# A change to a kernel

A Trainium2 kernel in Tile. Each change is traced through the code before it is run; then its result is given, and at the end why.

## The reference

~~~python
import numpy as np
import jax
import jax.numpy as jnp
def _softmax(x, axis=-1):
    return jax.nn.softmax(x, axis=axis)
def _gelu(x):
    return jax.nn.gelu(x, approximate=True)
def _silu(x):
    return jax.nn.silu(x)
def _sigmoid(x):
    return jax.nn.sigmoid(x)
def _layernorm(x, axis=-1, eps=1e-05):
    m = jnp.mean(x, axis=axis, keepdims=True)
    v = jnp.var(x, axis=axis, keepdims=True)
    return (x - m) / jnp.sqrt(v + eps)
def _scatter_add(tgt, idx, src, axis=0):
    return tgt.at[idx].add(src)
def _segment_sum(src, seg, n):
    return jax.ops.segment_sum(src, seg, n)
kernel_name = 'mk_gnn_ffn_d1_gnn_r8_933d51'
def setup_inputs(seed: int=0):
    np.random.seed(seed)
    _w = jnp.asarray
    def _rec_inputs():
        import jax
        import jax.numpy as jnp
        _gk = jax.random.key(seed)
        x = -8.776e-05 + 1 * jax.random.normal(jax.random.fold_in(_gk, 1), (1250, 512), jnp.float32)
        src = jax.random.randint(jax.random.fold_in(_gk, 2), (20000,), 0, 1250, jnp.int32)
        dst = jax.random.randint(jax.random.fold_in(_gk, 3), (20000,), 0, 1250, jnp.int32)
        _o = jnp.argsort(dst, stable=True)
        src = src[_o]
        dst = dst[_o]
        return (x, src, dst)
    x, src, dst = _rec_inputs()
    def _L0_gnn_setup():
        import jax, jax.numpy as jnp
        import numpy as np
        N_NODES = 1250
        N_EDGES = 20000
        D_IN = 512
        D_OUT = 512
        LEAKY_SLOPE = 0.01
        EPS = 1e-12
        key = jax.random.key(seed)
        k1, k2, k3, k4, k5, k6 = jax.random.split(key, 6)
        x = jax.random.normal(k1, (N_NODES, D_IN), dtype=jnp.float32)
        src = jax.random.randint(k2, (N_EDGES,), 0, N_NODES, dtype=jnp.int64)
        dst = jax.random.randint(k3, (N_EDGES,), 0, N_NODES, dtype=jnp.int64)
        scale = 1.0 / np.sqrt(D_IN)
        W_self = jax.random.normal(k4, (D_IN, D_OUT), dtype=jnp.float32) * scale
        W_neigh = jax.random.normal(k5, (D_IN, D_OUT), dtype=jnp.float32) * scale
        b = jax.random.normal(k6, (D_OUT,), dtype=jnp.float32) * scale
        return {'x': x, 'src': src, 'dst': dst, 'W_self': W_self, 'W_neigh': W_neigh, 'b': b}
    _L0_gnn_all = _L0_gnn_setup()
    _L0_gnn_in = {k: v for k, v in _L0_gnn_all.items() if k in ('W_self', 'W_neigh', 'b')}
    del _L0_gnn_all
    def _L0_ffn_setup():
        import jax, jax.numpy as jnp
        import numpy as np
        DIM = 512
        FFN_DIM = 1408
        GROUP = 128
        EPS = 1e-05
        def _quantize_weight(w, group_size):
            o, i = w.shape
            wg = w.reshape(o, i // group_size, group_size)
            scale = jnp.mean(jnp.abs(wg), axis=-1, keepdims=True) + EPS
            wq = jnp.clip(jnp.round(wg / scale), -1.0, 1.0) * scale
            return wq.reshape(o, i)
        def _bitlinear(x, w, group_size=GROUP):
            wq = w + jax.lax.stop_gradient(_quantize_weight(w, group_size) - w)
            return jnp.einsum('bsd,fd->bsf', x, wq)
        key = jax.random.key(seed)
        k_x, k_g, k_u, k_d = jax.random.split(key, 4)
        x = jax.random.normal(k_x, (8, 512, DIM), dtype=jnp.float32)
        sd_in = 1.0 / np.sqrt(DIM)
        sd_ffn = 1.0 / np.sqrt(FFN_DIM)
        w_gate = jax.random.normal(k_g, (FFN_DIM, DIM), dtype=jnp.float32) * sd_in
        w_up = jax.random.normal(k_u, (FFN_DIM, DIM), dtype=jnp.float32) * sd_in
        w_down = jax.random.normal(k_d, (DIM, FFN_DIM), dtype=jnp.float32) * sd_ffn
        return {'x': x, 'w_gate': w_gate, 'w_up': w_up, 'w_down': w_down}
    _L0_ffn_all = _L0_ffn_setup()
    _L0_ffn_in = {k: v for k, v in _L0_ffn_all.items() if k in ('w_gate', 'w_up', 'w_down')}
    del _L0_ffn_all
    return {'x': x, 'src': src, 'dst': dst, 'L0_gnn_W_self': _L0_gnn_in['W_self'], 'L0_gnn_W_neigh': _L0_gnn_in['W_neigh'], 'L0_gnn_b': _L0_gnn_in['b'], 'L0_ffn_w_gate': _L0_ffn_in['w_gate'], 'L0_ffn_w_up': _L0_ffn_in['w_up'], 'L0_ffn_w_down': _L0_ffn_in['w_down']}
def reference(x, src, dst, L0_gnn_W_self, L0_gnn_W_neigh, L0_gnn_b, L0_ffn_w_gate, L0_ffn_w_up, L0_ffn_w_down):
    import jax
    import jax.numpy as jnp
    def _L0_gnn_ref(x, src, dst, W_self, W_neigh, b):
        import jax, jax.numpy as jnp
        import numpy as np
        N_NODES = 1250
        N_EDGES = 20000
        D_IN = 512
        D_OUT = 512
        LEAKY_SLOPE = 0.01
        EPS = 1e-12
        msg_sum = jax.ops.segment_sum(x[src], dst, num_segments=N_NODES)
        deg = jax.ops.segment_sum(jnp.ones((src.shape[0],), x.dtype), dst, num_segments=N_NODES)
        neigh = msg_sum / jnp.maximum(deg, 1.0)[:, None]
        h = x @ W_self + neigh @ W_neigh + b
        h = jnp.where(h >= 0, h, LEAKY_SLOPE * h)
        norm = jnp.sqrt(jnp.sum(h * h, axis=1, keepdims=True))
        return h / jnp.maximum(norm, EPS)
    def _L0_ffn_ref(x, w_gate, w_up, w_down):
        import jax, jax.numpy as jnp
        import numpy as np
        DIM = 512
        FFN_DIM = 1408
        GROUP = 128
        EPS = 1e-05
        def _quantize_weight(w, group_size):
            o, i = w.shape
            wg = w.reshape(o, i // group_size, group_size)
            scale = jnp.mean(jnp.abs(wg), axis=-1, keepdims=True) + EPS
            wq = jnp.clip(jnp.round(wg / scale), -1.0, 1.0) * scale
            return wq.reshape(o, i)
        def _bitlinear(x, w, group_size=GROUP):
            wq = w + jax.lax.stop_gradient(_quantize_weight(w, group_size) - w)
            return jnp.einsum('bsd,fd->bsf', x, wq)
        gate = _bitlinear(x, w_gate)
        up = _bitlinear(x, w_up)
        h = jax.nn.silu(gate) * up
        return _bitlinear(h, w_down)
    x = x + _L0_gnn_ref(_layernorm(x, axis=-1), src, dst, L0_gnn_W_self, L0_gnn_W_neigh, L0_gnn_b)
    x = x + _L0_ffn_ref(_layernorm(x, axis=-1)[None], L0_ffn_w_gate, L0_ffn_w_up, L0_ffn_w_down)[0]
    return x
_drawn_inputs = setup_inputs
def setup_inputs(seed=0):
    import zlib
    import numpy as np
    out = dict(_drawn_inputs(seed))
    spreads = {}
    factors = {'L0_gnn_W_neigh': 5.211, 'L0_gnn_b': 8.0}
    for name, (base, spread) in spreads.items():
        noise = np.random.default_rng([zlib.crc32(name.encode()), seed]).standard_normal(out[name].shape)
        drawn = base * np.exp(spread * noise) if base else spread * noise
        out[name] = jnp.asarray(drawn.astype(out[name].dtype))
    for name, factor in factors.items():
        out[name] = (out[name] * factor).astype(out[name].dtype)
    return out
~~~

## The kernel

This version passes the check below.

~~~python
from contextlib import ExitStack
import concourse.bass as bass
import concourse.tile as tile
from concourse import mybir
from concourse._compat import with_exitstack
from concourse.masks import make_identity
F32 = mybir.dt.float32
F32R = mybir.dt.float32r
FP16 = mybir.dt.float16
BF16 = mybir.dt.bfloat16
I32 = mybir.dt.int32
AF = mybir.ActivationFunctionType
ALU = mybir.AluOpType
AX = mybir.AxisListType
PSUM = bass.MemoryType.PSUM
P = 128
N = 1250
E = 20000
D = 512
F = 1408
KC = D // P
FC = F // P
NT = (N + P - 1) // P
ROWS = [min(P, N - j * P) for j in range(NT)]
NG = NT // 2
RUN = [17] * (NT - 1) + [13]
EC = (E + P - 1) // P
EPAD = E + P * max(RUN)
NONE = 4096
XS = 1024.0
GBUF = 8
OC = 6
PRIO = 1500
BLOCKS = ((0, 4), (4, 8), (8, 11))
def merged(*streams):
    steps = []
    for n, (s, a, b) in enumerate(streams):
        total, at = sum(c for c, _ in s) or 1.0, 0.0
        for i, (c, f) in enumerate(s):
            steps.append((a + (b - a) * at / total, n, i, c, f))
            at += c
    return [(c, f) for _, _, _, c, f in sorted(steps, key=lambda t: t[:3])]
@with_exitstack
def gnn_ffn(ctx, tc, x, edges, dst_t, w_self, w_neigh, b, w_gate, w_up, w_down, out):
    nc = tc.nc
    V, S, T, G = nc.vector, nc.scalar, nc.tensor, nc.gpsimd
    one = ctx.enter_context(tc.tile_pool(name="one", bufs=1))
    dram = ctx.enter_context(tc.tile_pool(name="dram", bufs=1, space=bass.MemoryType.DRAM))
    w16 = ctx.enter_context(tc.tile_pool(name="w16", bufs=3))
    h4 = ctx.enter_context(tc.tile_pool(name="h4", bufs=8))
    t2 = ctx.enter_context(tc.tile_pool(name="t2", bufs=4))
    q1 = ctx.enter_context(tc.tile_pool(name="q1", bufs=2))
    gp = ctx.enter_context(tc.tile_pool(name="gp", bufs=GBUF))
    ohp = ctx.enter_context(tc.tile_pool(name="ohp", bufs=4))
    x1p = ctx.enter_context(tc.tile_pool(name="x1p", bufs=4))
    xtp = ctx.enter_context(tc.tile_pool(name="xtp", bufs=2))
    f1 = ctx.enter_context(tc.tile_pool(name="f1", bufs=4))
    sm = ctx.enter_context(tc.tile_pool(name="sm", bufs=4))
    ps = ctx.enter_context(tc.tile_pool(name="ps", bufs=8, space=PSUM))
    def t2k(tag="t2k"):
        return t2.tile([P, D], F32, name=tag, tag=tag, bufs=4)
    def raw2():
        return t2.tile([P, 2, D], F32, name="raw", tag="raw", bufs=3)
    def bank(shape, dt=F32, tag="mm"):
        bufs = {"mm": 2, "gate": 3, "agg": 2, "sm": 1}[tag]
        return ps.tile(shape, dt, name="bank_" + tag, tag=tag, bufs=bufs)
    LN_E = G
    LNS = ((0,), (1, 2, 3), tuple(range(4, NT)))
    SUMS = [V, S] * 6
    CMPS = [V] * FC
    TS = [G] * 3 + [V] * 8
    SCALES = [S, V] * 6
    D_SUM = V
    warm = one.tile([P, 1], F32, name="warm")
    V.memset(warm, 0.0)
    S.activation(warm, warm, AF.Silu)
    dst_i = f1.tile([P, EC], I32, name="dst_i", tag="a")
    identf = one.tile([P, P], F32, name="identf")
    make_identity(nc, identf)
    ident16 = one.tile([P, P], FP16, name="ident16")
    V.tensor_copy(ident16, identf)
    iota_i = f1.tile([P, P], I32, name="iota_i", tag="a")
    G.iota(iota_i, pattern=[[1, P]], base=0, channel_multiplier=0)
    iota16 = one.tile([P, P, OC], FP16, name="iota16")
    V.tensor_copy(iota16, iota_i[:, :, None].to_broadcast([P, P, OC]))
    run_i = one.tile([P, 2], I32, name="run_i")
    G.iota(run_i[:, 0:1], pattern=[[0, 1]], base=0, channel_multiplier=RUN[0])
    G.iota(run_i[:, 1:2], pattern=[[0, 1]], base=0, channel_multiplier=RUN[-1])
    run_f = one.tile([P, 2], F32, name="run_f")
    V.tensor_copy(run_f, run_i)
    ones_f = one.tile([P, P], F32, name="ones_f")
    V.memset(ones_f, 1.0)
    ones16 = one.tile([P, 1], FP16, name="ones16")
    V.memset(ones16, 1.0)
    bias_b = one.tile([P, D], F32, name="bias_b")
    def rsqrt(v, n, e=V):
        bufs = 4 if n <= 2 else 1
        r = sm.tile([P, n], F32, name="rs_r", tag=f"rs_r{n}", bufs=bufs)
        t = sm.tile([P, n], F32, name="rs_t", tag=f"rs_t{n}", bufs=bufs)
        u = sm.tile([P, n], F32, name="rs_u", tag=f"rs_u{n}", bufs=bufs)
        V.tensor_scalar(r.bitcast(I32), v.bitcast(I32), -0.5, float(0x5F3759DF), ALU.mult, ALU.add)
        e.tensor_tensor(t, r, r, ALU.mult)
        e.tensor_tensor(t, t, v, ALU.mult)
        e.tensor_scalar(u, t, 0.375, -1.25, ALU.mult, ALU.add)
        e.tensor_tensor(u, u, t, ALU.mult)
        if e is V:
            V.scalar_tensor_tensor(r, u, 1.875, r, ALU.add, ALU.mult)
        else:
            e.tensor_scalar(u, u, 1.875, None, ALU.add)
            e.tensor_tensor(r, u, r, ALU.mult)
        e.tensor_tensor(t, r, r, ALU.mult)
        e.tensor_tensor(t, t, v, ALU.mult)
        e.tensor_scalar(t, t, -0.5, 1.5, ALU.mult, ALU.add)
        e.tensor_tensor(r, r, t, ALU.mult)
        return r
    def stats(mv, xt):
        st = sm.tile([P, 6], F32, name="bn_st", tag="bn_st")
        V.bn_stats(st, xt)
        V.bn_aggr(mv, st)
    def split_r(dst_hi, dst_lo, src, lo_engine=None):
        S.activation(dst_hi, src, AF.Copy)
        (lo_engine or V).tensor_tensor(dst_lo, src, dst_hi.bitcast(F32), ALU.subtract)
    def load_x(j, tag):
        r = ROWS[j]
        pool = {"x1": x1p, "g": gp, "rl": t2}[tag]
        xt = pool.tile([P, D], F32, name=tag, tag=tag)
        if r < P:
            G.memset(xt, 0.0)
        nc.sync.dma_start(xt[:r], x[j * P:j * P + r, :])
        return xt
    deg = one.tile([P, NT], F32, name="deg")
    ed, dl = [], []
    def windows():
        dst_f = f1.tile([P, EC], F32, name="dst_f", tag="a")
        V.tensor_copy(dst_f, dst_i)
        below = one.tile([P, NT], F32, name="below")
        V.memset(below[:, 0:1], 0.0)
        junk = f1.tile([P, EC], F32, name="junk", tag="a")
        for j in range(1, NT):
            V.tensor_scalar(junk, dst_f, float(j * P), None, ALU.is_lt, ALU.add, accum_out=below[:, j:j + 1])
        start_ps = bank([P, NT])
        T.matmul(start_ps, ones_f, below, start=True, stop=True)
        start_i = one.tile([P, NT], I32, name="start_i")
        V.tensor_scalar(start_i[:, 0:NT - 1], start_ps[:, 0:NT - 1], run_f[:, 0:1], None, ALU.add)
        V.tensor_scalar(start_i[:, NT - 1:NT], start_ps[:, NT - 1:NT], run_f[:, 1:2], None, ALU.add)
        for j in range(NT):
            e = one.tile([P, RUN[j], 2], I32, name=f"ed{j}")
            G.indirect_dma_start(
                out=e.rearrange("p r c -> p (r c)"), out_offset=None, in_=edges,
                in_offset=bass.IndirectOffsetOnAxis(ap=start_i[:, j:j + 1], axis=0))
            ed.append(e)
    def local_dst(j):
        d_ = one.tile([P, RUN[j]], FP16, name=f"dl{j}")
        V.tensor_scalar(d_, ed[j][:, :, 1], float(-j * P), None, ALU.add)
        dl.append(d_)
    def load_gnn(w):
        raws = []
        for k in range(0, KC, 2):
            raw = raw2()
            nc.sync.dma_start(raw, w[k * P:(k + 2) * P, :].rearrange("(k p) d -> p k d", p=P))
            raws.append(raw)
        return raws
    wns = w16.tile([P, 2, KC, 2, D], FP16, name="wns", tag="w16")
    wsc = one.tile([P, 2], F32, name="wsc")
    wun = one.tile([P, 2], F32, name="wun")
    def split_gnn(i, raws, ex):
        ssq = sm.tile([P, 2], F32, name="ssq", tag="ssq")
        for h, raw in enumerate(raws):
            S.activation(wns[:, i, 2 * h:2 * h + 2, 0, :].bitcast(BF16), raw, AF.Square, accum_out=ssq[:, h:h + 1])
        f2 = bank([P, 1])
        for h in range(2):
            T.matmul(f2, ones_f, ssq[:, h:h + 1], start=(h == 0), stop=(h == 1))
        c, ic = wsc[:, i:i + 1], wun[:, i:i + 1]
        V.tensor_scalar(c.bitcast(I32), f2.bitcast(I32), -0.5, float(0x5F3759DF + (13 << 23)), ALU.mult, ALU.add)
        V.tensor_scalar(c.bitcast(I32), c.bitcast(I32), 0x7F800000, None, ALU.bitwise_and)
        V.tensor_scalar(ic.bitcast(I32), c.bitcast(I32), -1.0, float((254 + ex) << 23), ALU.mult, ALU.add)
        for h, raw in enumerate(raws):
            hi, lo = (wns[:, i, 2 * h:2 * h + 2, q, :] for q in range(2))
            S.activation(hi, raw, AF.Copy, scale=c)
            V.scalar_tensor_tensor(lo, raw, c, hi, ALU.mult, ALU.subtract)
        return [wns[:, i, k] for k in range(KC)]
    table = dram.tile([NT * P, 2 * D], FP16, name="table")
    base_d = dram.tile([NT * P, D], F32, name="base_d")
    def mm3(acc, xh, xl, wts, ks, last):
        for k in ks:
            T.matmul(acc, xh(k), wts[k][:, 0, :], start=(k == 0), stop=False)
        for k in ks:
            T.matmul(acc, xl(k), wts[k][:, 0, :], start=False, stop=False)
        for k in ks:
            T.matmul(acc, xh(k), wts[k][:, 1, :], start=False, stop=(k == last))
    def transpose4(src, tag):
        tp = bank([P, KC, P], tag=tag)
        for k in range(KC):
            T.transpose(tp[:, k, :], src[:, k * P:(k + 1) * P], identf)
        return tp
    xnt = {}
    def ln1(js, xts):
        n = len(js)
        mv = sm.tile([P, n, 2], F32, name="l_mv", tag=f"l_mv{n}", bufs=1)
        v = sm.tile([P, n], F32, name="l_v", tag=f"l_v{n}", bufs=1)
        for i in range(n):
            stats(mv[:, i, :], xts[i])
        V.tensor_scalar(v, mv[:, :, 1], 1e-5, None, ALU.add)
        rs = rsqrt(v, n, LN_E)
        LN_E.tensor_scalar(rs, rs, XS, None, ALU.mult)
        for i, j in enumerate(js):
            xn = t2k()
            V.tensor_scalar(xn, xts[i], mv[:, i, 0:1], rs[:, i:i + 1], ALU.subtract, ALU.mult)
            yield j, xn
    def xn_t(j, xn):
        tp = transpose4(xn, "agg")
        if j % 2 == 0:
            pair = h4.tile([P, 2, 2, KC, P], FP16, name="xh", tag="h4")
            xnt[j], xnt[j + 1] = pair[:, 0], pair[:, 1]
        xh = xnt[j]
        S.activation(xh[:, 0], tp, AF.Copy)
        V.tensor_tensor(xh[:, 1], tp, xh[:, 0], ALU.subtract)
    def product(j, wts):
        xh = xnt[j]
        y = bank([P, D], tag="gate")
        mm3(y, lambda k: xh[:, 0, k, :], lambda k: xh[:, 1, k, :], wts, range(KC), KC - 1)
        return y
    def neigh_part(j, wts):
        y = product(j, wts)
        yt = t2.tile([P, 2 * D], FP16, name="yt", tag="rl")
        a = S.activation(yt[:, 0:D], y, AF.Copy, scale=2.0 ** -12)
        v = V.scalar_tensor_tensor(yt[:, D:2 * D], y, 2.0 ** -12, yt[:, 0:D], ALU.mult, ALU.subtract)
        nc.sync.dma_start(table[j * P:(j + 1) * P, :], yt)
        return a.ins, v.ins
    kept = {}
    def self_part(j, wts):
        acc = product(j, wts)
        bt = t2k("rl" if j < 2 else "t2k")
        V.scalar_tensor_tensor(bt, acc, wun[:, 1:2], bias_b, ALU.mult, ALU.add)
        nc.sync.dma_start(base_d[j * P:(j + 1) * P, :], bt)
        kept[j] = bt
    wgt = one.tile([P, KC, F], FP16, name="wgt")
    wut = one.tile([P, 6, F], FP16, name="wut")
    s_all = one.tile([P, FC, 4, 2], F32, name="s_all")
    th_all = one.tile([P, FC, 8], F32, name="th_all")
    sg = one.tile([P, FC, KC], F32, name="sg")
    su = one.tile([P, FC, 2], F32, name="su")
    rf = one.tile([P, FC, 6], FP16, name="rf")
    rs_all = one.tile([P, FC, 6], F32, name="rs_all")
    wdt = []
    raws = {}
    junk16 = one.tile([P, P], BF16, name="junk16")
    def group_sums(raw, n, s, engine):
        if engine is S:
            for g in range(n):
                S.activation(junk16, raw[:, g], AF.Abs, accum_out=s[:, g:g + 1])
        else:
            V.tensor_reduce(s, raw, AX.X, ALU.add, apply_absolute_value=True)
    def grouped(raw):
        return raw.rearrange("p w (g i) -> p (w g) i", i=P)
    def sums(f, engine):
        group_sums(grouped(raws[f]), 2 * KC, s_all[:, f].rearrange("p a b -> p (a b)"), engine)
    def scales(f0, f1_):
        n = f1_ - f0
        s, th = s_all[:, f0:f1_], th_all[:, f0:f1_]
        sf = s.rearrange("p f a b -> p (f a b)")
        V.tensor_scalar(sf, sf, 1.0 / P, 1e-5, ALU.mult, ALU.add)
        V.tensor_scalar(th.rearrange("p f k -> p (f k)"), sf, 0.5, None, ALU.mult)
        ra = sm.tile([P, FC, 2], F32, name="q_ra", tag="q_ra", bufs=2)[:, 0:n]
        V.reciprocal(ra, s[:, :, 2:4, 0])
        V.tensor_scalar(sg[:, f0:f1_].rearrange("p f (a b) -> p f a b", b=2), s[:, :, 0:2], 1.0 / XS, None, ALU.mult)
        r = sm.tile([P, FC, 2], F32, name="q_r", tag="q_r", bufs=2)[:, 0:n]
        e = sm.tile([P, FC, 2], F32, name="q_e", tag="q_e", bufs=2)[:, 0:n]
        V.tensor_tensor(r, s[:, :, 2:4, 1], ra, ALU.mult)
        V.tensor_scalar(e, r, 1.0, None, ALU.max)
        V.tensor_scalar(e.bitcast(I32), e.bitcast(I32), 0x7F800000, None, ALU.bitwise_and)
        V.scalar_tensor_tensor(su[:, f0:f1_], e, 1.0 / (XS * XS), s[:, :, 2:4, 0], ALU.mult, ALU.mult)
        c = rs_all[:, f0:f1_, 0:4:2]
        q = rs_all[:, f0:f1_, 1:4:2]
        V.tensor_scalar(c.bitcast(I32), e.bitcast(I32), -1.0, float(264 << 23), ALU.mult, ALU.add)
        V.tensor_tensor(r, r, c, ALU.mult)
        V.tensor_copy(rf[:, f0:f1_, 0:4:2], c)
        V.tensor_copy(rf[:, f0:f1_, 1:4:2], r)
        V.tensor_copy(q, rf[:, f0:f1_, 1:4:2])
        V.tensor_tensor(rs_all[:, f0:f1_, 4:6], r, q, ALU.subtract)
        V.tensor_copy(rf[:, f0:f1_, 4:6], rs_all[:, f0:f1_, 4:6])
    def codes(raw, n, th, cmp_engine=V, t_engine=V):
        t = q1.tile([P, 2 * KC, P], FP16, name="q_t", tag="q_t")[:, 0:n]
        c = q1.tile([P, 2 * KC, P], FP16, name="q_c", tag="q_c")[:, 0:n]
        S.activation(t, raw, AF.Sign)
        S.activation(raw, raw, AF.Abs)
        cmp_engine.tensor_tensor(c, raw, th.to_broadcast([P, n, P]), ALU.is_gt)
        t_engine.tensor_tensor(t, t, c, ALU.mult)
        return t
    def prep_gate_up(f, cmp_engine=V, t_engine=V, scale_engine=V):
        fs = slice(f * P, (f + 1) * P)
        t = codes(grouped(raws.pop(f)), 2 * KC, th_all[:, f, :, None], cmp_engine, t_engine)
        nc.sync.dma_start(wgt[:, :, fs], t[:, 0:KC], transpose=True)
        w = q1.tile([P, 6, P], FP16, name="q_w", tag="q_w")
        if scale_engine is S:
            for i in range(6):
                S.activation(w[:, i], t[:, KC + (i if i < 4 else 2 * i - 7)], AF.Copy, scale=rs_all[:, f, i:i + 1])
        else:
            V.tensor_tensor(w[:, 0:4], t[:, KC:], rf[:, f, 0:4, None].to_broadcast([P, 4, P]), ALU.mult)
            V.tensor_tensor(w[:, 4:6], t[:, KC + 1::2], rf[:, f, 4:6, None].to_broadcast([P, 2, P]), ALU.mult)
        nc.sync.dma_start(wut[:, :, fs], w, transpose=True)
    DC = [(0, 4), (4, 4), (8, 3)]
    def prep_down(c, o2):
        f0, n = DC[c]
        rt = raw2()
        raw = rt.rearrange("p o d -> p (o d)")[:, 0:2 * n * P]
        nc.sync.dma_start(raw.rearrange("p (o d) -> p o d", o=2),
                          w_down[2 * o2 * P:(2 * o2 + 2) * P, f0 * P:(f0 + n) * P].rearrange("(o p) d -> p o d", p=P))
        raw = raw.rearrange("p (g i) -> p g i", i=P)
        s = sm.tile([P, 2 * KC], F32, name="q_s", tag="q_s")[:, 0:2 * n]
        th = sm.tile([P, 2 * KC], F32, name="q_th", tag="q_th")[:, 0:2 * n]
        group_sums(raw, 2 * n, s, D_SUM)
        V.tensor_scalar(s, s, 1.0 / P, 1e-5, ALU.mult, ALU.add)
        V.tensor_scalar(th, s, 0.5, None, ALU.mult)
        t = codes(raw, 2 * n, th[:, :, None])
        for g in range(2 * n):
            S.activation(raw[:, g], t[:, g], AF.Copy, scale=s[:, g:g + 1])
        if o2 == 0:
            wt = w16.tile([P, KC, 2, D], F32R, name="wt", tag="w16")
            wdt.extend(wt[:, k] for k in range(n))
            wds.append(wt)
        for i in range(2):
            o = 2 * o2 + i
            tp = bank([P, n, P])
            for g in range(n):
                T.transpose(tp[:, g, :], raw[:, i * n + g, :], identf)
            os_ = slice(o * P, (o + 1) * P)
            split_r(wds[c][:, 0:n, 0, os_], wds[c][:, 0:n, 1, os_], tp)
    wds = []
    def onehot(dcols, n):
        oh = ohp.tile([P, P, OC], FP16, name="oh", tag="oh")
        V.tensor_tensor(oh[:, :, 0:n], iota16[:, :, 0:n], dcols[:, None, :].to_broadcast([P, P, n]), ALU.is_equal)
        return oh
    def gather(idx):
        g = gp.tile([P, 2 * D], FP16, name="g", tag="g")
        G.indirect_dma_start(out=g, out_offset=None, in_=table[:, :],
                             in_offset=bass.IndirectOffsetOnAxis(ap=idx, axis=0))
        return g
    chunks = [(j, c) for j in range(NT) for c in range(RUN[j])]
    gs, ohs = {}, {}
    accs = {}
    def need_gather(n):
        while len(gs) <= min(n, len(chunks) - 1):
            j, c = chunks[len(gs)]
            gs[(j, c)] = gather(ed[j][:, c, 0:1])
    def need_onehot(n):
        while len(ohs) <= min(n, len(chunks) - 1):
            j, c = chunks[len(ohs)]
            m = min(OC, RUN[j] - c)
            if c == 0:
                local_dst(j)
            oh = onehot(dl[j][:, c:c + m], m)
            for i in range(m):
                ohs[(j, c + i)] = oh[:, :, i]
    def agg_chunk(n):
        j, c = chunks[n]
        if c == 0:
            accs[j] = (bank([P, D], tag="agg"), bank([P, 1], tag="sm"))
        acc, dg = accs[j]
        need_gather(n + GBUF - 2)
        need_onehot(n)
        g, oh = gs[(j, c)], ohs[(j, c)]
        last = c == RUN[j] - 1
        T.matmul(acc, oh, g[:, 0:D], start=(c == 0), stop=False)
        T.matmul(acc, oh, g[:, D:2 * D], start=False, stop=last)
        T.matmul(dg, oh, ones16, start=(c == 0), stop=last)
        if last:
            V.tensor_copy(deg[:, j:j + 1], dg)
    def node_loads(j):
        bt = t2k("rl")
        nc.sync.dma_start(bt, base_d[j * P:(j + 1) * P, :])
        return bt, load_x(j, "rl")
    def node_h(j, acc, degree, bt, ss):
        rd = sm.tile([P, 1], F32, name="rd", tag="rd")
        V.tensor_scalar(rd, degree, 1.0, None, ALU.max)
        V.reciprocal(rd, rd)
        V.tensor_scalar(rd, rd, wun[:, 0:1], None, ALU.mult)
        h = t2k()
        V.scalar_tensor_tensor(h, acc, rd, bt, ALU.mult, ALU.add)
        V.scalar_tensor_tensor(h, h, 0.01, h, ALU.mult, ALU.max)
        S.activation(bt, h, AF.Square, accum_out=ss)
        return h
    def node_a(hs, xrs, ss):
        n = len(hs)
        V.tensor_scalar(ss, ss, 1e-24, None, ALU.max)
        rn = rsqrt(ss, n)
        mv = sm.tile([P, n, 2], F32, name="n_mv", tag=f"n_mv{n}")
        x1s, xns = [], []
        for i in range(n):
            x1 = x1p.tile([P, D], F32, name="x1", tag="x1")
            V.scalar_tensor_tensor(x1, hs[i], rn[:, i:i + 1], xrs[i], ALU.mult, ALU.add)
            stats(mv[:, i, :], x1)
            x1s.append(x1)
        v = sm.tile([P, n], F32, name="n_v", tag=f"n_v{n}")
        V.tensor_scalar(v, mv[:, :, 1], 1e-5, None, ALU.add)
        rs = rsqrt(v, n)
        V.tensor_scalar(rs, rs, XS, None, ALU.mult)
        for i in range(n):
            xn = t2k()
            V.tensor_scalar(xn, x1s[i], mv[:, i, 0:1], rs[:, i:i + 1], ALU.subtract, ALU.mult)
            xns.append(xn)
        return x1s, xns
    def node_b(xn, xt_g, half, dma):
        sl = slice(half * P, (half + 1) * P)
        if dma:
            xl = q1.tile([P, 2, D], FP16, name="xl", tag="xl")
            S.activation(xl[:, 0], xn, AF.Copy)
            V.tensor_tensor(xl[:, 1], xn, xl[:, 0], ALU.subtract)
            nc.sync.dma_start(xt_g.rearrange("p i k n -> p (i k) n")[:, :, sl], xl.rearrange("p i d -> p (i d)"),
                              transpose=True)
        else:
            tp = transpose4(xn, "agg")
            S.activation(xt_g[:, 0, :, sl], tp, AF.Copy)
            V.tensor_tensor(xt_g[:, 1, :, sl], tp, xt_g[:, 0, :, sl], ALU.subtract)
    def ffn_steps(g, xt_g, x1s):
        n = P + ROWS[2 * g + 1]
        hs, pend = [], []
        def finish():
            f, pu, sl = pend.pop()
            u = f1.tile([P, 2 * P], F32, name="u", tag="u", bufs=2)[:, 0:n]
            S.activation(u, pu[:, 0], AF.Copy, scale=su[:, f, 0:1])
            V.scalar_tensor_tensor(u, pu[:, 1], su[:, f, 1:2], u, ALU.mult, ALU.add)
            hh = sl
            V.tensor_tensor(hh, u, sl, ALU.mult)
            if f % 2 == 0:
                hs.append(h4.tile([P, 2, 2, 2 * P], F32R, name="hp", tag="h4"))
            hp = hs[-1]
            S.activation(hp[:, 0, f % 2, 0:n], hh, AF.Copy)
            return hp[:, 1, f % 2, 0:n], hh, hp[:, 0, f % 2, 0:n].bitcast(F32)
        def chunk(f):
            fs = slice(f * P, (f + 1) * P)
            pg = [bank([P, 2, 2 * P], tag="gate") for _ in range(2)]
            for k in range(KC):
                o = pg[k // 2][:, k % 2, 0:n]
                T.matmul(o, wgt[:, k, fs], xt_g[:, 0, k, 0:n], start=True, stop=False)
                T.matmul(o, wgt[:, k, fs], xt_g[:, 1, k, 0:n], start=False, stop=True)
            a = f1.tile([P, 2 * P], F32, name="a", tag="a")[:, 0:n]
            S.activation(a, pg[0][:, 0, 0:n], AF.Copy, scale=sg[:, f, 0:1])
            lo = finish() if pend else None
            for k in range(1, KC):
                V.scalar_tensor_tensor(a, pg[k // 2][:, k % 2, 0:n], sg[:, f, k:k + 1], a, ALU.mult, ALU.add)
            if lo:
                V.tensor_tensor(*lo, ALU.subtract)
            sl = a
            S.activation(sl, a, AF.Silu)
            pu = bank([P, 2, 2 * P], tag="mm")[:, :, 0:n]
            for h in range(2):
                o, ka, kb = pu[:, h], 2 * h, 2 * h + 1
                T.matmul(o, wut[:, ka, fs], xt_g[:, 0, ka, 0:n], start=True, stop=False)
                T.matmul(o, wut[:, ka, fs], xt_g[:, 1, ka, 0:n], start=False, stop=False)
                T.matmul(o, wut[:, kb, fs], xt_g[:, 0, kb, 0:n], start=False, stop=False)
                T.matmul(o, wut[:, kb, fs], xt_g[:, 1, kb, 0:n], start=False, stop=False)
                T.matmul(o, wut[:, 4 + h, fs], xt_g[:, 0, kb, 0:n], start=False, stop=True)
            pend.append((f, pu, sl))
            if f == FC - 1:
                V.tensor_tensor(*finish(), ALU.subtract)
        dacc = {}
        def down(i, ks):
            j = 2 * g + i
            r = ROWS[j]
            if ks[0] == 0:
                dacc[i] = bank([P, D], tag="mm")[0:r]
            ts = slice(i * P, i * P + r)
            mm3(dacc[i], lambda k: hs[k // 2][:, 0, k % 2, ts], lambda k: hs[k // 2][:, 1, k % 2, ts], wdt, ks, FC - 1)
            if ks[-1] == FC - 1:
                ot = t2k()
                V.tensor_tensor(ot[0:r], dacc[i], x1s[i][0:r], ALU.add)
                nc.sync.dma_start(out[j * P:j * P + r, :], ot[0:r])
        steps = [(2.14, lambda f=f: chunk(f)) for f in range(FC)]
        for i in range(2):
            for ks in ((0, 1, 2), (3, 4, 5), (6, 7, 8), (9, 10)):
                steps.append((0.64 * len(ks), lambda i=i, ks=ks: down(i, ks)))
        return steps
    def run(steps):
        for _, f in steps:
            f()
    xin = [load_x(0, "x1")]
    wn_raw = load_gnn(w_neigh)
    xin += [load_x(j, "x1") for j in range(1, 4)]
    xin += [load_x(j, "g") for j in range(4, NT)]
    nc.sync.dma_start(dst_i, dst_t)
    early = [w16.tile([P, 4, 2, D], F32, name="early", tag="w16") for _ in range(2)]
    ws_raw = []
    def load_early(q):
        fs = slice(q * 4 * P, (q + 1) * 4 * P)
        for i, w in enumerate((w_gate, w_up)):
            nc.sync.dma_start(early[q][:, :, i, :], w[fs, :].rearrange("(f p) d -> p f d", p=P))
        for f in range(4):
            raws[4 * q + f] = early[q][:, f]
    load_early(0)
    with tc.high_priority():
        ready = [r for js in LNS[:2] for r in ln1(js, [xin[j] for j in js])]
    wn = split_gnn(0, wn_raw, 2)
    lns = ln1(LNS[2], [xin[j] for j in LNS[2]])
    xn_t(*ready[0])
    ydone = []
    for j in range(NT):
        if j + 1 < NT:
            xn_t(*ready[j + 1])
        ydone.append(neigh_part(j, wn))
        if j + 4 < NT:
            ready.append(next(lns))
        if j == 1:
            windows()
            ws_raw.extend(load_gnn(w_self))
            nc.sync.dma_start(bias_b, b.to_broadcast([P, D]))
        if j == 2:
            load_early(1)
    ws = split_gnn(1, ws_raw, -10)
    def sums_of(f):
        if f >= 8:
            raw = raw2()
            fs = slice(f * P, (f + 1) * P)
            nc.sync.dma_start(raw[:, 0, :], w_gate[fs, :])
            nc.sync.dma_start(raw[:, 1, :], w_up[fs, :])
            raws[f] = raw
        sums(f, SUMS[f])
    prep = []
    for a_, b_ in BLOCKS:
        prep += [(0.5, lambda f=f: sums_of(f)) for f in range(a_, b_)]
        prep.append((0.5, lambda a_=a_, b_=b_: scales(a_, b_)))
        prep += [(1.0, lambda f=f: prep_gate_up(f, CMPS[f], TS[f], SCALES[f])) for f in range(a_, b_)]
    downs = [(0.5, lambda c=c, o=o: prep_down(c, o)) for c in range(3) for o in range(KC // 2)]
    selfs = [(2.6, lambda j=j: self_part(j, ws)) for j in range(NT)]
    xts, x1s, loads, hv, ss = {}, {}, {}, {}, {}
    def node_1(j):
        g, i = divmod(j, 2)
        if i == 0:
            ss[g] = sm.tile([P, 2], F32, name="ss", tag="ss")
        with tc.high_priority(PRIO):
            node_chain(j, g, i)
    def node_chain(j, g, i):
        hv[j] = node_h(j, accs[j][0], deg[:, j:j + 1], loads[j][0], ss[g][:, i:i + 1])
        if g == 0:
            q, xns = node_a([hv[j]], [loads[j][1]], ss[g][:, i:i + 1])
            x1s[g] = x1s.get(g, []) + q
            if i == 0:
                xts[g] = xtp.tile([P, 2, KC, 2 * P], FP16, name="xt_g", tag="xt_g")
            node_b(xns[0], xts[g], i, False)
        elif i:
            x1s[g], xns = node_a([hv[j - 1], hv[j]], [loads[j - 1][1], loads[j][1]], ss[g])
            xts[g] = xtp.tile([P, 2, KC, 2 * P], FP16, name="xt_g", tag="xt_g")
            for q in range(2):
                node_b(xns[q], xts[g], q, True)
    def agg_steps(js):
        steps = []
        for j in js:
            n0 = chunks.index((j, 0))
            for c in range(RUN[j]):
                def f(j=j, c=c, n=n0 + c):
                    if c == 4:
                        loads[j] = (kept[j], xin[j]) if j < 2 else node_loads(j)
                    agg_chunk(n)
                steps.append((0.45, f))
            steps.append((0.0, lambda j=j: node_1(j)))
        return steps
    run(merged((selfs, 0.0, 1.0), (prep, 0.0, 1.0), (agg_steps((0, 1)), 0.0, 0.8)))
    for g in range(NG):
        steps = ffn_steps(g, xts[g], x1s[g])
        if g == 0:
            steps = merged((steps[:FC], 0.0, 1.0), (downs, 0.0, 1.0)) + steps[FC:]
        run(merged((steps, 0.0, 1.0), (agg_steps((2 * g + 2, 2 * g + 3)) if g + 1 < NG else [], 0.0, 0.65)))
    tot = one.tile([P, 1], F32, name="tot")
    V.tensor_reduce(tot, deg, AX.X, ALU.add)
    tot_ps = bank([1, 1], tag="sm")
    T.matmul(tot_ps, tot, ones_f[:, 0:1], start=True, stop=True)
    bad = one.tile([1, 1], I32, name="bad")
    V.tensor_scalar(bad, tot_ps, float(E), None, ALU.not_equal)
    rv = nc.values_load(bad[0:1, 0:1], min_val=0, max_val=1)
    with tc.If(rv):
        for g in range(NG):
            xt_g = xtp.tile([P, 2, KC, 2 * P], FP16, name="xt_g", tag="xt_g")
            for i in range(2):
                j = 2 * g + i
                acc = t2k()
                dg = one.tile([P, 1], F32, name="slow_deg")
                V.memset(acc, 0.0)
                V.memset(dg, 0.0)
                with tc.For_i(0, EC, 1) as c:
                    e = sm.tile([P, 2], I32, name="slow_e", tag="slow_e")
                    nc.sync.dma_start(e, edges[bass.ds(c * P, P), :])
                    d_ = sm.tile([P, 1], FP16, name="slow_d", tag="slow_d")
                    V.tensor_scalar(d_, e[:, 1:2], float(-j * P), None, ALU.add)
                    gt = gather(e[:, 0:1])
                    oh = onehot(d_, 1)[:, :, 0]
                    pa = bank([P, D], tag="agg")
                    T.matmul(pa, oh, gt[:, 0:D], start=True, stop=False)
                    T.matmul(pa, oh, gt[:, D:2 * D], start=False, stop=True)
                    pd = bank([P, 1], tag="sm")
                    T.matmul(pd, oh, ones16, start=True, stop=True)
                    V.tensor_tensor(acc, pa, acc, ALU.add)
                    V.tensor_tensor(dg, pd, dg, ALU.add)
                if i == 0:
                    ssg = sm.tile([P, 2], F32, name="ss", tag="ss")
                bt, xr = node_loads(j)
                hv[i] = (node_h(j, acc, dg, bt, ssg[:, i:i + 1]), xr)
            xs, xns = node_a([hv[0][0], hv[1][0]], [hv[0][1], hv[1][1]], ssg)
            for i in range(2):
                node_b(xns[i], xt_g, i, False)
            run(ffn_steps(g, xt_g, xs))
_ORDER = ["x", "edges", "dst_t", "L0_gnn_W_self", "L0_gnn_W_neigh", "L0_gnn_b",
          "L0_ffn_w_gate", "L0_ffn_w_up", "L0_ffn_w_down"]
def layout(inputs):
    import numpy as np
    a = {k: np.ascontiguousarray(v) for k, v in inputs.items()}
    src, dst = a.pop("src"), a.pop("dst")
    edges = np.empty((EPAD, 2), np.int32)
    edges[:E, 0] = src
    edges[:E, 1] = dst
    edges[E:, 0] = 0
    edges[E:, 1] = NONE
    a["edges"] = edges
    dst_t = np.full((P * EC,), NONE, np.int32)
    dst_t[:E] = dst
    a["dst_t"] = dst_t.reshape(P, EC)
    a["L0_gnn_b"] = a["L0_gnn_b"].reshape(1, D)
    return {k: a[k] for k in _ORDER}
def kernel(**inputs):
    import concourse.bacc as bacc
    from concourse.bass_utils import run_bass_kernel_spmd
    arrays = {f"in_{k}_dram": v for k, v in layout(inputs).items()}
    nc = bacc.Bacc("TRN2", target_bir_lowering=False, num_devices=1)
    args = [nc.dram_tensor(k, v.shape, mybir.dt.from_np(v.dtype), kind="ExternalInput").ap()
            for k, v in arrays.items()]
    args.append(nc.dram_tensor("out_0_dram", (N, D), F32, kind="ExternalOutput").ap())
    with tile.TileContext(nc, schedule_with_timeline_sim=True) as tc:
        gnn_ffn(tc, *args)
    r = run_bass_kernel_spmd(nc, [arrays], core_ids=[0])
    return r.results[0]["out_0_dram"]
TLS = True
~~~

## The check

Each version is built for the chip and then run in the instruction-level simulator with its race detector on. The run must end, and the outputs must be finite and agree with the reference within bounds. A version can fail by a data race, a semaphore race, a deadlock, NaN or inf, wrong values, a read of memory that it has not written, or a refusal by the build. The simulator fills memory that was never written with NaN and refuses most reads of bytes that still belong to an earlier tile. Tile gives a tile its slot at its first write; tiles of one tag take their slots in the order in which the code first writes them, while other ready work may be reordered; a deadlock over slots is found when the kernel is built.

## Change 1, to the kernel above

~~~diff
--- before.py
+++ after.py
@@ -64,9 +64,10 @@
     def bank(shape, dt=F32, tag="mm"):
         bufs = {"mm": 2, "gate": 3, "agg": 2, "sm": 1}[tag]
         return ps.tile(shape, dt, name="bank_" + tag, tag=tag, bufs=bufs)
-    LN_E = G
-    LNS = ((0,), (1, 2, 3), tuple(range(4, NT)))
-    SUMS = [V, S] * 6
+    LN_ES = (V, V, G, G, G)
+    LNS = ((0,), (1,), (2, 3), (4, 5, 6), (7, 8, 9))
+    SUMS = [S, S, S, S] + [V, S] * 4
+    CW = 4
     CMPS = [V] * FC
     TS = [G] * 3 + [V] * 8
     SCALES = [S, V] * 6
@@ -93,25 +94,30 @@
     ones16 = one.tile([P, 1], FP16, name="ones16")
     V.memset(ones16, 1.0)
     bias_b = one.tile([P, D], F32, name="bias_b")
-    def rsqrt(v, n, e=V):
-        bufs = 4 if n <= 2 else 1
+    def rsqrt(v, n, e=V, scale=1.0):
+        bufs = 4 if n <= 2 else 2
         r = sm.tile([P, n], F32, name="rs_r", tag=f"rs_r{n}", bufs=bufs)
         t = sm.tile([P, n], F32, name="rs_t", tag=f"rs_t{n}", bufs=bufs)
         u = sm.tile([P, n], F32, name="rs_u", tag=f"rs_u{n}", bufs=bufs)
+        def square_v(o, q):
+            if n == 1 and e is V:
+                V.scalar_tensor_tensor(o, q, v, q, ALU.mult, ALU.mult)
+            else:
+                e.tensor_tensor(o, q, q, ALU.mult)
+                e.tensor_tensor(o, o, v, ALU.mult)
+        def shifted(o, q, c, m):
+            if e is V:
+                V.scalar_tensor_tensor(o, q, c, m, ALU.add, ALU.mult)
+            else:
+                e.tensor_scalar(o, q, c, None, ALU.add)
+                e.tensor_tensor(o, o, m, ALU.mult)
         V.tensor_scalar(r.bitcast(I32), v.bitcast(I32), -0.5, float(0x5F3759DF), ALU.mult, ALU.add)
-        e.tensor_tensor(t, r, r, ALU.mult)
-        e.tensor_tensor(t, t, v, ALU.mult)
-        e.tensor_scalar(u, t, 0.375, -1.25, ALU.mult, ALU.add)
-        e.tensor_tensor(u, u, t, ALU.mult)
-        if e is V:
-            V.scalar_tensor_tensor(r, u, 1.875, r, ALU.add, ALU.mult)
-        else:
-            e.tensor_scalar(u, u, 1.875, None, ALU.add)
-            e.tensor_tensor(r, u, r, ALU.mult)
-        e.tensor_tensor(t, r, r, ALU.mult)
-        e.tensor_tensor(t, t, v, ALU.mult)
-        e.tensor_scalar(t, t, -0.5, 1.5, ALU.mult, ALU.add)
-        e.tensor_tensor(r, r, t, ALU.mult)
+        square_v(t, r)
+        shifted(u, t, -10.0 / 3, t)
+        shifted(r, u, 5.0, r)
+        square_v(t, r)
+        e.tensor_scalar(u, t, -0.5 * 0.375 ** 3 * scale, 1.5 * 0.375 * scale, ALU.mult, ALU.add)
+        e.tensor_tensor(r, r, u, ALU.mult)
         return r
     def stats(mv, xt):
         st = sm.tile([P, 6], F32, name="bn_st", tag="bn_st")
@@ -194,15 +200,14 @@
             T.transpose(tp[:, k, :], src[:, k * P:(k + 1) * P], identf)
         return tp
     xnt = {}
-    def ln1(js, xts):
+    def ln1(js, xts, e=V):
         n = len(js)
-        mv = sm.tile([P, n, 2], F32, name="l_mv", tag=f"l_mv{n}", bufs=1)
-        v = sm.tile([P, n], F32, name="l_v", tag=f"l_v{n}", bufs=1)
+        mv = sm.tile([P, n, 2], F32, name="l_mv", tag=f"l_mv{n}", bufs=2)
+        v = sm.tile([P, n], F32, name="l_v", tag=f"l_v{n}", bufs=2)
         for i in range(n):
             stats(mv[:, i, :], xts[i])
         V.tensor_scalar(v, mv[:, :, 1], 1e-5, None, ALU.add)
-        rs = rsqrt(v, n, LN_E)
-        LN_E.tensor_scalar(rs, rs, XS, None, ALU.mult)
+        rs = rsqrt(v, n, e, XS)
         for i, j in enumerate(js):
             xn = t2k()
             V.tensor_scalar(xn, xts[i], mv[:, i, 0:1], rs[:, i:i + 1], ALU.subtract, ALU.mult)
@@ -284,7 +289,9 @@
         c = q1.tile([P, 2 * KC, P], FP16, name="q_c", tag="q_c")[:, 0:n]
         S.activation(t, raw, AF.Sign)
         S.activation(raw, raw, AF.Abs)
-        cmp_engine.tensor_tensor(c, raw, th.to_broadcast([P, n, P]), ALU.is_gt)
+        for h in ((0, n),) if CW >= n else ((0, CW), (CW, n)):
+            q = slice(*h)
+            cmp_engine.tensor_tensor(c[:, q], raw[:, q], th[:, q].to_broadcast([P, h[1] - h[0], P]), ALU.is_gt)
         t_engine.tensor_tensor(t, t, c, ALU.mult)
         return t
     def prep_gate_up(f, cmp_engine=V, t_engine=V, scale_engine=V):
@@ -393,8 +400,7 @@
             x1s.append(x1)
         v = sm.tile([P, n], F32, name="n_v", tag=f"n_v{n}")
         V.tensor_scalar(v, mv[:, :, 1], 1e-5, None, ALU.add)
-        rs = rsqrt(v, n)
-        V.tensor_scalar(rs, rs, XS, None, ALU.mult)
+        rs = rsqrt(v, n, V, XS)
         for i in range(n):
             xn = t2k()
             V.tensor_scalar(xn, x1s[i], mv[:, i, 0:1], rs[:, i:i + 1], ALU.subtract, ALU.mult)
@@ -489,16 +495,17 @@
             raws[4 * q + f] = early[q][:, f]
     load_early(0)
     with tc.high_priority():
-        ready = [r for js in LNS[:2] for r in ln1(js, [xin[j] for j in js])]
+        ready = [r for js, e in zip(LNS[:1], LN_ES) for r in ln1(js, [xin[j] for j in js], e)]
     wn = split_gnn(0, wn_raw, 2)
-    lns = ln1(LNS[2], [xin[j] for j in LNS[2]])
+    lns = (r for js, e in zip(LNS[1:], LN_ES[1:]) for r in ln1(js, [xin[j] for j in js], e))
     xn_t(*ready[0])
+    ready += [next(lns) for _ in range(2)]
     ydone = []
     for j in range(NT):
         if j + 1 < NT:
             xn_t(*ready[j + 1])
         ydone.append(neigh_part(j, wn))
-        if j + 4 < NT:
+        if j + 3 < NT:
             ready.append(next(lns))
         if j == 1:
             windows()
@@ -536,7 +543,7 @@
             x1s[g] = x1s.get(g, []) + q
             if i == 0:
                 xts[g] = xtp.tile([P, 2, KC, 2 * P], FP16, name="xt_g", tag="xt_g")
-            node_b(xns[0], xts[g], i, False)
+            node_b(xns[0], xts[g], i, True)
         elif i:
             x1s[g], xns = node_a([hv[j - 1], hv[j]], [loads[j - 1][1], loads[j][1]], ss[g])
             xts[g] = xtp.tile([P, 2, KC, 2 * P], FP16, name="xt_g", tag="xt_g")
~~~

### Trace

1. Hunks in order.
- H1: `LN_ES`, five `LNS` groups of sizes 1, 1, 2, 3, 3, `SUMS` with four leading `S`, `CW = 4`.
- H2: `rsqrt` rewritten with a `scale` argument; tags `rs_r/t/u{n}`, bufs 2 for n = 3.
- H3: `ln1` takes an engine; tags `l_mv{n}`, `l_v{n}` get bufs 2; XS is folded into `rsqrt`.
- H4: the compare in `codes` is split at column group 4.
- H5: `node_a` folds XS into `rsqrt`.
- H6: the prologue's `ready` list and lookahead; tags `t2k` (4 slots), `h4` (8), `agg` banks.
- H7: `node_b` for g = 0 takes the DMA transpose; tags `xl`, `xt_g`.

2. H2 algebra. The old step is r1 = r(1.875 − 1.25t + 0.375t²), with t = v·r².
- New: `shifted(u, t, -10.0 / 3, t)` gives u = t² − (10/3)t. `shifted(r, u, 5.0, r)` should give r' = (u+5)·r.
- 0.375·(t² − 10/3·t + 5) = 0.375t² − 1.25t + 1.875, so r1 = 0.375·r'.
- The Newton step r1(1.5 − 0.5·v·r1²) equals r'(1.5·0.375 − 0.5·0.375³·v·r'²). This matches `e.tensor_scalar(u, t, -0.5 * 0.375 ** 3 * scale, 1.5 * 0.375 * scale, ...)` followed by `r * u`.
- The constants are right provided each helper computes what its name says.

3. `square_v` on V with n == 1: `scalar_tensor_tensor(o, q, v, q, mult, mult)` is (r·v)·r.
- `v` is a `[P, 1]` fp32 SBUF operand starting at partition 0, either `l_v1`, `n_v1` or `ss[g][:, i:i + 1]`. It is a legal pointer scalar, of the same form as `rd` in `node_h`.
- For n > 1 the two `tensor_tensor` lines write o = t and read r, then v. t is distinct from both, so no input is lost.

4. `shifted` on V: one instruction, (q + c)·m. With o = r and m = r, each element is read and written by the same instruction at the same address, as the old line `V.scalar_tensor_tensor(r, u, 1.875, r, ...)` did. The result is (u+5)·r. This covers LN groups (0,) and (1,) and every call from `node_a`.

5. `shifted` on G: two instructions, `e.tensor_scalar(o, q, c, None, ALU.add)` then `e.tensor_tensor(o, o, m, ALU.mult)`. Does the first destroy m?
- First call: o = u, q = t, m = t. u = t − 10/3, then u·t. m survives.
- Second call, `shifted(r, u, 5.0, r)`: o = r and m = r. The first instruction writes r = u + 5 over the seed. The second computes r·r = (u+5)².
- The old branch kept the seed by writing into u: `e.tensor_scalar(u, u, 1.875, None, ALU.add)`. No line in the new code saves r.
- `LN_ES[2:]` is G, G, G, paired by `zip(LNS[1:], LN_ES[1:])` with (2,3), (4,5,6) and (7,8,9). Tiles 2 to 9, rows 256 to 1249, take this branch.

6. Numbers for that branch. The variance of a row of x is near 1.
- The seed bits for v = 1.0: 0x5F3759DF − 0x3F800000/2 = 0x5F3759DF − 0x1FC00000 = 0x3F7759DF, about 0.966. So t ≈ 0.9335.
- u = 0.9335·(0.9335 − 3.3333) ≈ −2.240, and u + 5 ≈ 2.760.
- Correct: r' = 2.760·0.966 ≈ 2.667. Actual: r = 2.760² ≈ 7.62.
- Then t = 58.0 and u = XS·(0.5625 − 0.02637·58.0) = XS·(−0.967). The result is rs ≈ −7.37·XS in place of 1.0·XS.
- The first layernorm of eight tiles has the wrong sign and about seven times the size.

7. Does that stay finite? The risks are the fp16 stores.
- `xn_t`: `S.activation(xh[:, 0], tp, AF.Copy)` writes FP16, whose maximum is 65504. xn = (x − mean)·rs.
- Spread of rs over rows: v has standard deviation √(2/512) ≈ 0.0625, so it reaches about 1.2. At v = 1.2 the seed is about 0x3F7759DF − 0x0CCCCD, that is 0.916. t ≈ 1.007, u + 5 ≈ 2.657, r ≈ 7.06, t ≈ 59.8, factor −1.015, rs ≈ −7.17·XS.
- At v = 1.1: seed 0.941, t ≈ 0.974, u + 5 ≈ 2.702, r ≈ 7.30, t ≈ 58.6, factor −0.983, rs ≈ −7.18·XS.
- At v = 0.85: seed about 1.08, t ≈ 0.996, r ≈ 7.14, t ≈ 43.3, factor −0.58.
- So |rs| ≤ about 7.4·1024 ≈ 7600. Overflow needs |x − mean| > 8.6, and the largest of about 500,000 normal draws is near 5. xh peaks near 38,000, which is finite.
- `neigh_part`: `yt[:, 0:D]` is y·2⁻¹² in FP16. `c` is a power of two near 2¹³/‖W‖_F, so an entry of c·W has rms at most 8192/512 = 16. y has rms about 1024·7.4·16·√512 ≈ 2.7e6, and times 2⁻¹² that is 670. The peaks are a few thousand, which is finite.
- `self_part` stays in fp32. `node_a` normalises h by `rn` on V and layernorms again correctly, so the FFN inputs keep their usual range.
- h changes sign in its matrix terms, so the normalised row, with entries near 1/√512 ≈ 0.044, is wrong in most elements. Tiles 0 and 1 are also affected through gathers from `table`.

8. H6, the count of `next(lns)`. The generator yields 9 items. Two are taken up front, and `j + 3 < NT` holds for j = 0..6, taking 7 more, 9 in total.
- At j = 0, `ready` holds 0, 1, 2; `ready[1]` is read and 3 is appended. At j = 4, `ready[5]` exists (appended at j = 2). At j = 8, `ready[9]` exists (appended at j = 6). No index fails.
- `t2k` slots: xn of j+3 is written after `xn_t` of j+1 in code order. At most xn j+2 and j+3 are pending, under 4.
- `l_mv3`, `l_v3` and `rs_*3` have two users and 2 slots. `l_mv1` likewise has two users and 2 slots. `rs_*1` has 4 slots, and the `ln1` tiles are released before `node_a` needs them. These tags form no cycle.

9. H4. For n = 8 the slices are (0,4) and (4,8). For n = 6 (`DC[2]`, 2·3) they are (0,4) and (4,6). `th` is `[P, n, 1]` in both callers, so `th[:, q]` broadcasts to `[P, 4, P]` or `[P, 2, P]`. All of `c[:, 0:n]` is written before `t * c`.

10. H1 `SUMS` has 12 entries, and f runs to 10. The S branch of `group_sums` writes `s[:, g:g + 1]` for g = 0..7, covering all 8 columns of `s_all[:, f]` before `scales` reads them.

11. H7. For g = 0, `xl` (2 slots in `q1`) is filled by S and V, then transposed into columns 0:128 and 128:256 of `xt_g` for all (i, k).
- The dtype is 2 bytes and the destination is SBUF.
- The Trainium skill's DMA page warns that transposes from different streams corrupt each other. Every transposing DMA here is issued from `nc.sync`, so there is one stream.
- `ffn_steps(0)` reads columns 0:256, all written. SBUF growth from the extra bufs is a few small tiles.

12. Weighing. No build refusal, slot cycle or unwritten read follows from steps 3, 4 and 8 to 11. Step 5 is certain on every schedule: the GpSimd branch of `shifted` squares u + 5 and loses the seed. Step 7 leaves a margin of about 1.7 to the fp16 limit, so inf is unlikely. The forecast is a run that ends with finite values far from the reference.

Verdict before the run: it gives wrong values (chance of passing: 2 in 100).

### Result

The version gave wrong values.

~~~text
output 0 (1250, 512): relative error 6.291e-02 (under 2e-2 is asked for); farthest at (394, 211): 0.04691775515675545 for 0.39501050114631653
~~~

## Trying a fix

Step 5 found it. Row 394 of the message lies in tile 3, in the G-engine group (2, 3), and the relative error 6.291e-02 exceeds 2e-2. The repair must form `q + c` outside `m`; `u` is free for that in both calls, so the helper itself is mended.

~~~diff
--- before.py
+++ after.py
@@ -110,6 +110,6 @@
                 V.scalar_tensor_tensor(o, q, c, m, ALU.add, ALU.mult)
             else:
-                e.tensor_scalar(o, q, c, None, ALU.add)
-                e.tensor_tensor(o, o, m, ALU.mult)
+                e.tensor_scalar(u, q, c, None, ALU.add)
+                e.tensor_tensor(o, u, m, ALU.mult)
         V.tensor_scalar(r.bitcast(I32), v.bitcast(I32), -0.5, float(0x5F3759DF), ALU.mult, ALU.add)
         square_v(t, r)
~~~

On G the first call now gives u = (t − 10/3)·t, and the second gives u = u + 5, then r = u·r with the seed intact. The scaled last step then yields XS/√v. No tile, slot or instruction is added, and `u` is rewritten only after its last use. The remaining risk is a hidden second fault, such as in the DMA transpose for g = 0, whose layout matches the later groups; it looks small. Chance of passing: 94 in 100.

The patched version passed the check.

The run confirms the simulator's check for the patched version, which was not run on a chip. The patch cures the fault: the G branch forms the sum in `u` and keeps `m`. It gives up nothing of the change and adds no instruction. The helper now uses `u` as scratch, so a call must not pass `u` as `m`, and `u` must not hold another value that is needed later. Both printed calls meet this. The hunks of the change were not tested one by one, so none is proven alone.

## Why change 1 failed

A two-instruction helper must not overwrite an operand that its second instruction still reads. The rule comes from the code. Before the change the G branch was protected because it added into the scratch tile: `e.tensor_scalar(u, u, 1.875, None, ALU.add)`. Nothing in the fault depends on the simulator: the failing version would also square `u + 5` on a chip (not run).

The trace in hindsight. The forecast of wrong values was right. Step 5 decided it by following o = m = r through the two GpSimd instructions, and step 6's numbers recount correctly.

The figures of step 7 that were recounted hold too, for example at v = 0.85: the seed is 0x3F7759DF + 0x133333 = 0x3F8A8D12, about 1.082. Near v = 0.93 the seed is 1.002, r ≈ 7.61 and t ≈ 53.8, which gives rs of about −6.5·XS, inside the stated bound.

The failing run compared finite values, which agrees with step 7's view of fp16 overflow. The patched version keeps the lines cleared in steps 8 to 11 and passed with them, in the simulator only.

To carry over. When one fused instruction is given a two-instruction fallback for another engine, check every call where the output is also an input. The first instruction must not overwrite an operand that the second still reads.
